# A change to a kernel

A Trainium2 kernel in raw Bass. Each change is traced through the code before it is run; then its result is given, and at the end why.

## The inputs

From the reference program:

~~~python
kernel_name = 'mk_vit_tower_d1_tok_img768_r4_cf57db'
~~~

The reference program's inputs, by name, type and shape:

~~~text
x: float32 [32, 96, 96, 3]
L0_tok_W: float32 [768, 192]
L0_tok_b: float32 [192]
L0_tok_emb_table: float32 [38, 192]
L0_attn_w_qkv: float32 [576, 192]
L0_attn_w_proj: float32 [192, 192]
L0_attn_b_proj: float32 [192]
L0_ffn_ln1_g: float32 [192]
L0_ffn_ln1_b: float32 [192]
L0_ffn_in_proj_w: float32 [576, 192]
L0_ffn_in_proj_b: float32 [576]
L0_ffn_out_proj_w: float32 [192, 192]
L0_ffn_out_proj_b: float32 [192]
L0_ffn_ln2_g: float32 [192]
L0_ffn_ln2_b: float32 [192]
L0_ffn_router_w: float32 [8, 192]
L0_ffn_router_b: float32 [8]
L0_ffn_w1: float32 [8, 192, 768]
L0_ffn_b1: float32 [8, 768]
L0_ffn_w2: float32 [8, 768, 192]
L0_ffn_b2: float32 [8, 192]
~~~

## The kernel

This version passes the check below. Parts that the changes do not touch are left out, as marked.

~~~python
from contextlib import ExitStack
import numpy as np
import concourse.bass as bass
from concourse import mybir
F32 = mybir.dt.float32
F32R = mybir.dt.float32r
ALU = mybir.AluOpType
ACT = mybir.ActivationFunctionType
AX = mybir.AxisListType
IMAGES, GRID, PATCH, D = 32, 6, 16, 192
TOK = GRID * GRID + 1
PADS = 64 - TOK
S = TOK + 1
NB = 3
R = NB * S
T = -(-IMAGES // NB)
FIRST_IMAGE = [min(NB * t, IMAGES - NB) for t in range(T)]
PD = PATCH * PATCH * 3
PC = PD // 128
H, DH = 12, 16
HC, CH = 4, 3
KB = D - 128
ONES = KB
AUG = KB + 7
GROUPS = T * H
ITERS = 6
SLOTS = 2 * ITERS
E, DFF = 8, 768
FC = DFF // 128
EPS = 1e-5
MASK = -(2.0 ** 40)
ROOT = float(np.float32(np.sqrt(PADS)))
C_ID, C_IDW, C_NEG, C_W, C_WINV, C_HALF = 0, 128, 243, 357, 358, 359
C_COLS = 360
def build(nc, patches, pos, consts, aug1, aug2, w_tok, b_tok, row_mask, wqk1, wv1, wproj1, wqk2, wv2,
          wproj2, router, w1, b1, w2, b2, affine, out):
    with ExitStack() as ctx:
        early = ExitStack()
        def sb(name, shape, dtype=F32, stack=ctx):
            return stack.enter_context(nc.sbuf_tensor(name, shape, dtype))
        def psum(name, shape):
            return ctx.enter_context(nc.psum_tensor(name, shape, F32))
        def sem(name):
            return ctx.enter_context(nc.semaphore(name))
        def sems(name, n):
            return [sem(f"{name}{i}") for i in range(n)]
        cst = sb("cst", [128, C_COLS])
        ident = cst[:, C_ID:C_ID + 128]
        idw = cst[0:R, C_IDW:C_IDW + R + 1]
        neg_eye = cst[0:R, C_NEG:C_NEG + R]
        wcol = cst[0:R, C_W:C_W + 1]
        winv = cst[0:R, C_WINV:C_WINV + 1]
        half = cst[0:R, C_HALF:C_HALF + 1]
        wtok = sb("wtok", [128, PC, D])
        btok = sb("btok", [1, D])
        rmask = sb("rmask", [1, R])
        post = sb("post", [R, D])
        wqk = [[sb(f"wqk{l}{k}", [128, 2, CH * 128]) for k in range(2)] for l in range(2)]
        wv = [[sb(f"wv{l}{k}", [128, D]) for k in range(2)] for l in range(2)]
        wo = [[sb(f"wo{l}{k}", [128, D]) for k in range(2)] for l in range(2)]
        wr = [sb(f"wr{k}", [128, E]) for k in range(2)]
        b2t = sb("b2t", [E, D])
        aff = sb("aff", [128, 8])
        b1t = sb("b1t", [128, E, FC])
        pt = sb("pt", [128, PC * R])
        nrm = sb("nrm", [R, D])
        stats = sb("stats", [R, 6])
        mv = sb("mv", [R, 2])
        veps = sb("veps", [R, 1])
        rstd = sb("rstd", [R, 1])
        xta = sb("xta", [128, R])
# ... lines 72 to 85 left out
        avall = sb("avall", [R, GROUPS, DH + 2])
        comball = sb("comball", [R, T, E])
        red = sb("red", [R, 2])
        redall = sb("redall", [R, 2])
        cc = sb("cc", [R, 1])
        cinv = sb("cinv", [R, 1])
        nos = sb("nos", [R, D])
        nrm2 = sb("nrm2", [R, D])
        stats2 = sb("stats2", [R, 6])
        mv2 = sb("mv2", [R, 2])
        veps2 = sb("veps2", [R, 1])
        rstd2 = sb("rstd2", [R, 1])
        aot = [sb(f"aot{k}", [128, R]) for k in range(2)]
        aos = sb("aos", [R, D])
        xps = sb("xps", [R, D])
        xmt = [sb(f"xmt{k}", [128, R]) for k in range(2)]
        lg = sb("lg", [R, 2 * E])
        top8 = sb("top8", [R, 8])
        top2 = sb("top2", [R, 8])
        lrep = sb("lrep", [R, 2 * E])
        sel = sb("sel", [R, E])
        lsh = sb("lsh", [R, E])
        pe8 = sb("pe8", [R, E])
        psel = sb("psel", [R, E])
        psum1 = sb("psum1", [R, 1])
        pinv1 = sb("pinv1", [R, 1])
        cmb = sb("cmb", [R, E])
        cmbt = sb("cmbt", [E, R])
        xm_hi = sb("xm_hi", [128, T * R], F32R)
        xm_lo = sb("xm_lo", [128, T * R], F32R)
        xm_end = sb("xm_end", [128, T * R], F32R)
        hf = [sb(f"hf{k}", [128, NB * R]) for k in range(2)]
        w1t = [[sb(f"w1t{p}{k}", [128, DFF]) for k in range(2)] for p in range(2)]
        w2t = [sb(f"w2t{p}", [128, FC, D]) for p in range(2)]
        gall = sb("gall", [R, GROUPS, R], stack=early)
        X = [sb(f"x_{s}", [R, HC, R], stack=early) for s in range(CH)]
        P = [sb(f"p_{s}", [R, HC, R], stack=early) for s in range(CH)]
        Y = [sb(f"y_{s}", [R, HC, R], stack=early) for s in range(CH)]
        W = [sb(f"w_{s}", [R, HC, R], stack=early) for s in range(CH)]
# ... lines 125 to 132 left out
        inv_bank, f = bank[0:3], bank[3:8]
# ... lines 134 to 143 left out
        q_sb, k_sb, v_sb = sem("q_sb"), sem("k_sb"), sem("v_sb")
        prt_ps, prt_sb, av_sb = sem("prt_ps"), sem("prt_sb"), sem("av_sb")
        dve_step, pool_step = sem("dve_step"), sem("pool_step")
        sc_ps, g_ps = sems("sc_ps", CH), sems("g_ps", CH)
        sub_done, exp_done, pr_done = sems("sub_done", CH), sems("exp_done", CH), sems("pr_done", CH)
        red_done, redall_done, cinv_step = sem("red_done"), sem("redall_done"), sem("cinv_step")
        x_done, x74_done, y_done = sems("x_done", CH), sems("x74_done", CH), sems("y_done", CH)
        p_done, w_done, half_ps = sems("p_done", CH), sems("w_done", CH), sems("half_ps", CH)
        n_ps, nos_sb = sems("n_ps", CH), sems("nos_sb", CH)
        a_not_ps, a_not_sb, a_proj_ps = sem("a_not_ps"), sem("a_not_sb"), sem("a_proj_ps")
        a_var, a_rstd, a_pool, a_step = sem("a_var"), sem("a_rstd"), sem("a_pool"), sem("a_step")
        a_norm, a_xt_ps, a_xt_sb = sem("a_norm"), sem("a_xt_ps"), sem("a_xt_sb")
        a_q_ps, a_k_ps, a_v_ps = sem("a_q_ps"), sem("a_k_ps"), sem("a_v_ps")
        a_q_sb, a_k_sb, a_v_sb = sem("a_q_sb"), sem("a_k_sb"), sem("a_v_sb")
        a_sc_ps, a_sub, a_exp, a_prt_ps, a_prt_sb = sem("a_sc_ps"), sem("a_sub"), sem("a_exp"), sem("a_prt_ps"), sem("a_prt_sb")
        b_av_ps, b_ao, b_aot_ps, b_aot_sb, b_mix_ps = sem("b_av_ps"), sem("b_ao"), sem("b_aot_ps"), sem("b_aot_sb"), sem("b_mix_ps")
        b_xp, b_acc, b_var, b_rstd, b_pool, b_step = sem("b_xp"), sem("b_acc"), sem("b_var"), sem("b_rstd"), sem("b_pool"), sem("b_step")
        b_norm, b_xmt_ps, b_xmt_sb, b_xmall = sem("b_norm"), sem("b_xmt_ps"), sem("b_xmt_sb"), sem("b_xmall")
# ... lines 162 to 172 left out
        y_used = sems("y_used", 4)
        BLOCKS = [(0, 3), (3, 3), (6, 3), (9, 2)]
        Y_USES = [len([j for j in range(T) if j % 4 == b]) for b in range(4)]
        Y_TILES = [[j for k in (b, b + 2) for j in range(BLOCKS[k][0], sum(BLOCKS[k]))] for b in range(2)]
        W1_SPLITS, W2_SPLITS, XM_SPLITS = 4, 2, 4
        started = sem("started")
        primed = [prt_sb, av_sb, v_sb, k_sb, *sub_done, *exp_done, *g_ps, *n_ps, *nos_sb, *x_done, *half_ps,
                  low_done, *gelu_done, *y_ps, *y_used]
        def at(semaphore, count):
            count = count + 1 if any(semaphore is x for x in primed) else count
            return max(count, 0) if isinstance(count, int) else count
        def gate(eng):
            eng.nop(nofuse=True)
        block = ctx.enter_context(nc.Block())
        def heads(b, n, m=HC):
            return b[0:R, 0:m * n].rearrange("p (j n) -> p j n", n=n)
        def rounds(eng, one):
            for g in range(3):
                one(g, True, g >= 1, g >= 2, False)
            with eng.Fori(3, T) as g:
                one(g, True, True, True, True)
            for g in range(T, T + 3):
                one(g, False, g < T + 1, g < T + 2, True)
        def passes(eng, one):
            one(-2, False, False, True)
            one(-1, False, True, True)
            with eng.Fori(0, T - 2) as t:
                one(t, True, True, True)
            one(T - 2, True, True, False)
            one(T - 1, True, False, False)
        class Chain:
            def __init__(self, eng, sem_):
                self.eng, self.sem, self.base, self.n = eng, sem_, 0, 0
            def done(self, ins):
                self.n += 1
                ins.then_inc(self.sem, 1)
            def wait(self):
                self.eng.wait_ge(self.sem, at(self.sem, self.base + self.n))
# ... lines 211 to 235 left out
            def load_expert(e, p):
                sp.dma_start(w1t[p][0][:, :], w1[e, 0:128, :]).then_inc(expert_in[p], 16)
                for half in range(2):
                    sp.dma_start(w1t[p][1][half * KB:(half + 1) * KB, :], w1[e, 128:D, :]).then_inc(expert_in[p], 16)
                sp.dma_start(w2t[p][:, :, :], w2[e, :, :].rearrange("p (c d) -> p c d", c=FC)).then_inc(expert_in[p], 16)
# ... lines 241 to 258 left out
        CONSTS_IN = 16 * 11
        WEIGHTS_IN = 16 * 13
        FIXED = 6
        @block.tensor
        def _(pe):
            mm = nc.tensor.matmul
            def tr(dst, src, n):
                return nc.tensor.transpose(dst, src, ident[0:n, 0:n])
            def to_features(src, b):
                tr(b[:, 0:R], src[:, 0:128], R)
                return tr(b[0:KB, R:2 * R], src[:, 128:D], R)
            def queries_or_keys(q, l, xb, dst):
                w = wqk[l]
                for c in range(CH):
                    mm(dst[:, c * R:(c + 1) * R], w[0][:, q, c * 128:(c + 1) * 128], xta[:, :], start=True, stop=False)
                    last = mm(dst[:, c * R:(c + 1) * R], w[1][0:AUG, q, c * 128:(c + 1) * 128], xb[0:AUG, :],
                              start=False, stop=True)
                return last
            def linear(src, w, k, dst, n=D):
                mm(dst[0:R, 0:n], src[0][:, :], w[0][:, :], start=True, stop=False)
                return mm(dst[0:R, 0:n], src[1][0:k, :], w[1][0:k, :], start=False, stop=True)
            def scores(c, dst):
                return mm(dst[0:R, 0:HC * R], qt[:, c * R:(c + 1) * R], ktm[:, c, :, :].rearrange("p j n -> p (j n)"),
                          start=True, stop=True)
            pe.wait_ge(consts_in, at(consts_in, CONSTS_IN))
            mm(f0[0:R, 0:D], rmask[0:1, :], btok[0:1, :], start=True, stop=True).then_inc(bias_ps, 1)
            def embed(t):
                pe.wait_ge(patches_in, at(patches_in, 16 * (t + 1)))
                for k in range(PC):
                    last = mm(f1[0:R, 0:D], pt[:, k * R:(k + 1) * R], wtok[:, k, :], start=(k == 0), stop=(k == PC - 1))
                last.then_inc(lin_ps, 1)
            def hidden_to_features(t):
                pe.wait_ge(norm_done, at(norm_done, t + 1))
                to_features(nrm, f1).then_inc(xt_ps, 1)
            def keys1(t):
                pe.wait_ge(xt_sb, at(xt_sb, 2 * (t + 1)))
                pe.wait_ge(sub_done[1], at(sub_done[1], t))
                queries_or_keys(1, 0, xtb1, scp[1]).then_inc(k_ps, 1)
            def queries1(t):
                pe.wait_ge(sub_done[2], at(sub_done[2], t))
                queries_or_keys(0, 0, xtb1, scp[2]).then_inc(q_ps, 1)
            def values1(t):
                pe.wait_ge(v_sb, at(v_sb, t))
                linear([xta, xtb1], wv[0], KB, f0).then_inc(v_ps, 1)
            def scores1(t, c):
                if c == 0:
                    pe.wait_ge(q_sb, at(q_sb, t + 1))
                    pe.wait_ge(k_sb, at(k_sb, HC * (t + 1)))
                    pe.wait_ge(sub_done[0], at(sub_done[0], t))
                scores(c, scp[c]).then_inc(sc_ps[c], 1)
            def transpose1(t, c):
                pe.wait_ge(pr_done[c], at(pr_done[c], t + 1))
                pe.wait_ge(prt_sb, at(prt_sb, CH * t + c))
                for j in range(HC):
                    last = mm(btp[0:R, j * (R + 1):(j + 1) * (R + 1)], pr[:, c, j, :], idw, start=True, stop=True)
                last.then_inc(prt_ps, 1)
            def gram(t, c):
                pe.wait_ge(prt_sb, at(prt_sb, CH * t + c + 1))
                pe.wait_ge(av_sb, at(av_sb, CH * t + c))
                if c == 0:
                    pe.wait_ge(v_sb, at(v_sb, t + 1))
                n = R + DH + 1
                for j in range(HC):
                    b = (gp, avp)[j // 2]
                    last = mm(b[0:R, j % 2 * n:(j % 2 + 1) * n], prt[:, c, j, 0:R], prt[:, c, j, :], start=True, stop=True)
                last.then_inc(g_ps[c], 1)
# ... lines 325 to 351 left out
            pe.wait_ge(weights_in, at(weights_in, WEIGHTS_IN))
            def half_step(g, k):
                n = k // 2
                for s in range(CH):
                    if k % 2 == 0:
                        pe.wait_ge(x_done[s], at(x_done[s], 7 * g + n + 1))
                        if n == 0:
                            pe.wait_ge(nos_sb[s], at(nos_sb[s], g))
                        left, right = X[s], X[s]
                    else:
                        pe.wait_ge(p_done[s], at(p_done[s], ITERS * g + n + 1))
                        pe.wait_ge(w_done[s], at(w_done[s], ITERS * g + n + 1))
                        left, right = P[s], W[s]
                    for j in range(HC):
                        last = mm(inv_bank[s][0:R, j * R:(j + 1) * R], left[:, j, :], right[:, j, :], start=True, stop=True)
                    last.then_inc(half_ps[s], 1)
            def apply_inverse(g):
                for s in range(CH):
                    pe.wait_ge(x_done[s], at(x_done[s], 7 * g + 7))
                    for j in range(HC):
                        last = mm(inv_bank[s][0:R, j * DH:(j + 1) * DH], X[s][:, j, :],
                                  avall[:, g * H + (s * HC + j), 0:DH], start=True, stop=True)
                    last.then_inc(n_ps[s], 1)
            def transpose2(t, c):
                pe.wait_ge(a_exp, at(a_exp, CH * t + c + 1))
                for j in range(HC):
                    last = tr(f[2][0:R, j * R:(j + 1) * R], pr[:, c, j, :], R)
                last.then_inc(a_prt_ps, 1)
            def attend(t, c):
                pe.wait_ge(a_prt_sb, at(a_prt_sb, CH * t + c + 1))
                for j in range(HC):
                    last = mm(f[3][0:R, j * (DH + 1):(j + 1) * (DH + 1)], prt[:, c, j, 0:R], v1[:, c * HC + j, :],
                              start=True, stop=True)
                last.then_inc(b_av_ps, 1)
            def stage_a(t, k):
                if k == 0:
                    for s in range(CH):
                        pe.wait_ge(nos_sb[s], at(nos_sb[s], t + 1))
                    pe.wait_ge(b_lg, at(b_lg, t - 1))
                    to_features(nos, f[0]).then_inc(a_not_ps, 1)
                if k == 1:
                    pe.wait_ge(a_not_sb, at(a_not_sb, 2 * (t + 1)))
                    pe.wait_ge(b_xmt_sb, at(b_xmt_sb, 2 * (t - 1)))
                    linear(aot, wo[0], KB + 1, f[1]).then_inc(a_proj_ps, 1)
                if k == 5:
                    pe.wait_ge(a_norm, at(a_norm, t + 1))
                    to_features(nrm, f[0]).then_inc(a_xt_ps, 1)
                if k == 6:
                    pe.wait_ge(a_xt_sb, at(a_xt_sb, 2 * (t + 1)))
                    pe.wait_ge(a_prt_sb, at(a_prt_sb, CH * t))
                    queries_or_keys(0, 1, xtb2, f[2]).then_inc(a_q_ps, 1)
                    pe.wait_ge(b_ao, at(b_ao, CH * t))
                    queries_or_keys(1, 1, xtb2, f[3]).then_inc(a_k_ps, 1)
                if k == 7:
                    pe.wait_ge(a_q_sb, at(a_q_sb, t + 1))
                    linear([xta, xtb2], wv[1], KB + 1, f[2]).then_inc(a_v_ps, 1)
                if k == 8:
                    pe.wait_ge(a_k_sb, at(a_k_sb, HC * (t + 1)))
                    scores(0, f[3]).then_inc(a_sc_ps, 1)
                if k == 9:
                    pe.wait_ge(c_b2, at(c_b2, t - 1))
                    scores(1, f[4]).then_inc(a_sc_ps, 1)
                if k == 10:
                    pe.wait_ge(a_sub, at(a_sub, CH * t + 1))
                    scores(2, f[3]).then_inc(a_sc_ps, 1)
                if k == 11:
                    pe.wait_ge(a_v_sb, at(a_v_sb, t + 1))
                    transpose2(t, 0)
            def stage_b(t, k):
                if k < 2:
                    pe.wait_ge(a_prt_sb, at(a_prt_sb, CH * t + k + 1))
                    transpose2(t, k + 1)
                if k == 1:
                    pe.wait_ge(a_sub, at(a_sub, CH * t + CH))
                    attend(t, 0)
                if k in (2, 3):
                    pe.wait_ge(b_ao, at(b_ao, CH * t + k - 1))
                    attend(t, k - 1)
                if k == 5:
                    pe.wait_ge(b_ao, at(b_ao, CH * (t + 1)))
                    to_features(aos, f[1]).then_inc(b_aot_ps, 1)
                if k == 6:
                    pe.wait_ge(b_aot_sb, at(b_aot_sb, 2 * (t + 1)))
                    linear(aot, wo[1], KB + 1, f[0]).then_inc(b_mix_ps, 1)
                if k == 9:
                    pe.wait_ge(b_norm, at(b_norm, t + 1))
                    to_features(nrm2, f[1]).then_inc(b_xmt_ps, 1)
                if k == 10:
                    pe.wait_ge(b_xmt_sb, at(b_xmt_sb, 2 * (t + 1)))
                    linear(xmt, wr, KB + 1, f[0], E).then_inc(b_router_ps, 1)
            def stage_c(t, k):
                if k == 1:
                    pe.wait_ge(c_cmb, at(c_cmb, t + 1))
                    pe.wait_ge(a_sub, at(a_sub, min(CH * (t + 1) + 2, CH * T) if isinstance(t, int) else CH * (t + 1) + 2))
                    tr(f[4][0:E, 0:R], cmb[:, :], R).then_inc(c_cmbt_ps, 1)
                if k == 2:
                    pe.wait_ge(c_cmbt_sb, at(c_cmbt_sb, t + 1))
                    mm(f[4][0:R, 0:D], cmbt[:, :], b2t[:, :], start=True, stop=True).then_inc(c_b2_ps, 1)
            def one(g, inverse, a, b, c):
                for k in range(SLOTS):
                    if inverse:
                        half_step(g, k)
                    if a:
                        stage_a(g - 1, k)
                    if b:
                        stage_b(g - 2, k)
                    if c:
                        stage_c(g - 3, k)
                if inverse:
                    apply_inverse(g)
            rounds(pe, one)
            pe.wait_ge(b_xmall, at(b_xmall, XM_SPLITS * T))
            pe.wait_ge(c_b2, at(c_b2, T))
            def hidden(e, p, blk):
                t0, nt = BLOCKS[blk]
                cols = slice(t0 * R, (t0 + nt) * R)
                for f in range(FC):
# ... lines 469 to 475 left out
                    mm(dst, w1_hi[p][1][:, w], xm_end[:, cols], start=False, stop=False)
                    mm(dst, w1_hi[p][0][:, w], xm_hi[:, cols], start=False, stop=True).then_inc(h_ps, 1)
            def down(e, p, blk):
                t0, nt = BLOCKS[blk]
# ... lines 480 to 503 left out
        def _(act):
            def copy(dst, src):
                return nc.scalar.activation(dst, src, ACT.Copy)
            def affine_out(dst, src, k, which):
                n = 128 if k == 0 else KB
                c = 4 * k + 2 * which
                return nc.scalar.activation(dst, src, ACT.Identity, bias=aff[0:n, c + 1:c + 2], scale=aff[0:n, c:c + 1])
            def keys_out(src, done):
                for j in range(0, 2):
                    q = slice(32 * j, 32 * j + 32)
                    copy(ktm[q, :, j, :], src[q, 0:CH * R].rearrange("p (c n) -> p c n", n=R)).then_inc(done, 1)
            def by_head(ap):
                return ap.rearrange("p (h d) -> p h d", d=DH)
            def xt_out(t):
                act.wait_ge(xt_ps, at(xt_ps, t + 1))
                copy(xta[:, :], f1[:, 0:R]).then_inc(xt_sb, 1)
                copy(xtb1[0:KB, :], f1[0:KB, R:2 * R]).then_inc(xt_sb, 1)
            def qk_out(t):
                act.wait_ge(k_ps, at(k_ps, t + 1))
                act.wait_ge(fixed, at(fixed, FIXED))
                keys_out(scp[1], k_sb)
                act.wait_ge(q_ps, at(q_ps, t + 1))
                copy(qt[:, :], scp[2][:, 0:CH * R]).then_inc(q_sb, 1)
            def v_out(t):
                act.wait_ge(v_ps, at(v_ps, t + 1))
                act.wait_ge(g_ps[2], at(g_ps[2], t))
                copy(prt[:, :, :, R:R + DH].rearrange("p c j d -> p (c j) d"), by_head(f0[0:R, 0:D])).then_inc(v_sb, 1)
            def exp1(t, c):
                act.wait_ge(sub_done[c], at(sub_done[c], t + 1))
                nc.scalar.activation(pr[:, c], sd[:, c], ACT.Exp, scale=DH ** -0.5).then_inc(exp_done[c], 1)
            def prt_out(t, c):
                act.wait_ge(prt_ps, at(prt_ps, CH * t + c + 1))
                gate(act)
                src = heads(btp, R + 1)
                copy(avall[:, bass.ds(t * H + c * HC, HC), DH + 1:DH + 2], src[:, :, R:R + 1])
                copy(prt[:, c, :, 0:R], src[:, :, 0:R]).then_inc(prt_sb, 1)
            def gram_out(t, c):
                act.wait_ge(g_ps[c], at(g_ps[c], t + 1))
                gate(act)
                for i, b in enumerate((gp, avp)):
                    src = heads(b, R + DH + 1, 2)
                    copy(gall[:, bass.ds(t * H + (c * HC + 2 * i), 2), :], src[:, :, 0:R])
                    last = copy(avall[:, bass.ds(t * H + (c * HC + 2 * i), 2), 0:DH + 1], src[:, :, R:R + DH + 1])
                last.then_inc(av_sb, 1)
# ... lines 548 to 573 left out
            def x74(s, count):
                act.wait_ge(x_done[s], at(x_done[s], count))
                nc.scalar.activation(Y[s][:, :, :], X[s][:, :, :], ACT.Copy, scale=1.75).then_inc(x74_done[s], 1)
            def half_step(g, k):
                n = k // 2
                for s in range(CH):
                    if k % 2 == 0:
                        act.wait_ge(half_ps[s], at(half_ps[s], SLOTS * g + k + 1))
                        copy(P[s][:, :, :], heads(inv_bank[s], R)).then_inc(p_done[s], 1)
                    elif n < ITERS - 1:
                        x74(s, 7 * g + n + 2)
            def features_out(dst, src, done):
                copy(dst[0][:, :], src[:, 0:R]).then_inc(done, 1)
                copy(dst[1][0:KB, :], src[0:KB, R:2 * R]).then_inc(done, 1)
            def affine_out2(dst, src, done, which):
                affine_out(dst[0][:, :], src[:, 0:R], 0, which).then_inc(done, 1)
                affine_out(dst[1][0:KB, :], src[0:KB, R:2 * R], 1, which).then_inc(done, 1)
            def transpose_out(t, c):
                act.wait_ge(a_prt_ps, at(a_prt_ps, CH * t + c + 1))
                copy(prt[:, c, :, 0:R], heads(f[2], R)).then_inc(a_prt_sb, 1)
            def stage_a(t, k):
                if k == 0:
                    act.wait_ge(a_not_ps, at(a_not_ps, t + 1))
                    features_out(aot, f[0], a_not_sb)
                if k == 5:
                    act.wait_ge(a_xt_ps, at(a_xt_ps, t + 1))
                    affine_out2([xta, xtb2], f[0], a_xt_sb, 0)
                if k == 6:
                    act.wait_ge(a_q_ps, at(a_q_ps, t + 1))
                    copy(qt[:, :], f[2][:, 0:CH * R]).then_inc(a_q_sb, 1)
                    act.wait_ge(a_k_ps, at(a_k_ps, t + 1))
                    keys_out(f[3], a_k_sb)
                if k == 7:
                    act.wait_ge(a_v_ps, at(a_v_ps, t + 1))
                    copy(v1[:, :, 0:DH], by_head(f[2][0:R, 0:D])).then_inc(a_v_sb, 1)
                if 9 <= k:
                    c = k - 9
                    act.wait_ge(a_sub, at(a_sub, CH * t + c + 1))
                    nc.scalar.activation(pr[:, c], sd[:, c], ACT.Exp, scale=DH ** -0.5).then_inc(a_exp, 1)
                if k == 11:
                    transpose_out(t, 0)
            def stage_b(t, k):
                if k < 2:
                    transpose_out(t, k + 1)
                if k == 5:
                    act.wait_ge(b_aot_ps, at(b_aot_ps, t + 1))
                    features_out(aot, f[1], b_aot_sb)
                if k == 9:
                    act.wait_ge(b_xmt_ps, at(b_xmt_ps, t + 1))
                    act.wait_ge(b_xmall, at(b_xmall, XM_SPLITS * t))
                    affine_out2(xmt, f[1], b_xmt_sb, 1)
                if k == 11:
                    act.wait_ge(b_lsh, at(b_lsh, t + 1))
                    nc.scalar.activation(pe8[:, :], lsh[:, :], ACT.Exp).then_inc(b_pe8, 1)
            def stage_c(t, k):
                if k == 1:
                    act.wait_ge(c_cmbt_ps, at(c_cmbt_ps, t + 1))
                    copy(cmbt[:, :], f[4][0:E, 0:R]).then_inc(c_cmbt_sb, 1)
            def one(g, inverse, a, b, c):
                if inverse:
# ... lines 634 to 638 left out
                    if a:
                        stage_a(g - 1, k)
                    if b:
                        stage_b(g - 2, k)
                    if c:
                        stage_c(g - 3, k)
                if inverse:
                    for s in range(CH):
                        act.wait_ge(n_ps[s], at(n_ps[s], g + 1))
                        copy(nos[:, s * HC * DH:(s + 1) * HC * DH], inv_bank[s][0:R, 0:HC * DH]).then_inc(nos_sb[s], 1)
            rounds(act, one)
            def gelus(e, blk):
                nt = BLOCKS[blk][1]
                for f in range(FC):
                    i = blk * FC + f
                    act.wait_ge(h_ps, at(h_ps, e * FC * 4 + i + 1))
                    if f == 0:
                        act.wait_ge(y_ps[blk % 2], at(y_ps[blk % 2], e * len(Y_TILES[blk % 2]) + (3 if blk > 1 else 0)))
                    gate(act)
                    nc.scalar.activation(h_hi[blk % 2][:, f, 0:nt * R], h_bank[i % 4][:, 0:nt * R], ACT.Gelu,
                                         bias=b1t[:, e, f:f + 1]).then_inc(high_done, 1)
                    act.wait_ge(low_done, at(low_done, e * FC * 4 + max(i - 1, 0)))
                    gate(act)
                    nc.scalar.activation(hf[i % 2][:, 0:nt * R], h_bank[i % 4][:, 0:nt * R], ACT.Gelu,
                                         bias=b1t[:, e, f:f + 1]).then_inc(gelu_done[i % 4], 1)
# ... lines 664 to 668 left out
        def _(dve):
            V = nc.vector
            def norm_stats(ch, st, m, src, var_sem):
                ch.wait()
                gate(dve)
                ch.done(V.bn_stats(st[:, :], src))
                ch.wait()
                gate(dve)
                V.bn_aggr(m[:, :], st[:, :]).then_inc(var_sem, 1)
            def wide(ap):
                return ap.unsqueeze(2).to_broadcast([R, HC, R])
            def shift(ch, c, src, done):
                ch.done(V.tensor_reduce(mx[:, c, :], heads(src, R), axis=AX.X, op=ALU.max))
                ch.wait()
                V.tensor_tensor(sd[:, c], heads(src, R), wide(mx[:, c, :]), ALU.subtract).then_inc(done, 1)
            def keys_out(src, done):
                for j in range(2, HC):
                    q = slice(32 * j, 32 * j + 32)
                    V.tensor_copy(ktm[q, :, j, :], src[q, 0:CH * R].rearrange("p (c n) -> p c n", n=R)).then_inc(done, 1)
# ... lines 688 to 699 left out
            def front1_a(t):
                dve.wait_ge(lin_ps, at(lin_ps, t + 1))
                c1.done(V.tensor_tensor(hall[:, t, :], f1[0:R, 0:D], post[:, :], ALU.add))
                norm_stats(c1, stats, mv, hall[:, t, :], var_done)
            def front1_b(t):
                dve.wait_ge(rstd_done, at(rstd_done, t + 1))
                V.tensor_scalar(nrm[:, :], hall[:, t, :], mv[:, 0:1], rstd[:, :], ALU.subtract, ALU.mult).then_inc(norm_done, 1)
            def k_out(t):
                dve.wait_ge(k_ps, at(k_ps, t + 1))
                keys_out(scp[1], k_sb)
            def shift1(t, c):
                dve.wait_ge(sc_ps[c], at(sc_ps[c], t + 1))
                dve.wait_ge(exp_done[c], at(exp_done[c], t))
                shift(c1, c, scp[c], sub_done[c])
# ... lines 714 to 728 left out
            PER_PASS = 2 + CH * (1 + 6)
            BEFORE = {-2: 0}
# ... lines 731 to 764 left out
            def half_step(g, k):
                n = k // 2
                for s in range(CH):
                    if k % 2 == 0:
                        dve.wait_ge(p_done[s], at(p_done[s], ITERS * g + n + 1))
                        dve.wait_ge(y_done[s], at(y_done[s], ITERS * g + n + 1))
                        V.scalar_tensor_tensor(W[s][:, :, :], P[s][:, :, :], -0.25, Y[s][:, :, :], ALU.mult, ALU.add)\
                            .then_inc(w_done[s], 1)
                    else:
                        dve.wait_ge(half_ps[s], at(half_ps[s], SLOTS * g + k + 1))
                        V.scalar_tensor_tensor(X[s][:, :, :], X[s][:, :, :], 3.25, heads(inv_bank[s], R), ALU.mult, ALU.add)\
                            .then_inc(x_done[s], 1)
            def shift2(t, c, src):
                dve.wait_ge(a_sc_ps, at(a_sc_ps, CH * t + c + 1))
                shift(ca, c, src, a_sub)
            def attention_out(t, c):
                dve.wait_ge(b_av_ps, at(b_av_ps, CH * t + c + 1))
                av = heads(f[3], DH + 1)
                cb.done(V.reciprocal(zs[:, c, :].unsqueeze(2), av[:, :, DH:DH + 1]))
                cb.wait()
                V.tensor_tensor(aos[:, c * HC * DH:(c + 1) * HC * DH].rearrange("p (j d) -> p j d", d=DH),
                                av[:, :, 0:DH], zs[:, c, :].unsqueeze(2).to_broadcast([R, HC, DH]), ALU.mult).then_inc(b_ao, 1)
            def stage_a(t, k):
                if k == 1:
                    dve.wait_ge(a_proj_ps, at(a_proj_ps, t + 1))
                    ca.done(V.tensor_tensor(hall[:, t, :], hall[:, t, :], f[1][0:R, 0:D], ALU.add))
                    norm_stats(ca, stats, mv, hall[:, t, :], a_var)
                if k == 2:
                    dve.wait_ge(a_rstd, at(a_rstd, 2 * t + 1))
                    ca.done(V.tensor_scalar(uall[:, t, :], hall[:, t, :], mv[:, 0:1], rstd[:, :], ALU.subtract, ALU.mult))
                    norm_stats(ca, stats, mv, uall[:, t, :], a_var)
                if k == 4:
                    dve.wait_ge(a_rstd, at(a_rstd, 2 * t + 2))
                    V.tensor_scalar(nrm[:, :], uall[:, t, :], mv[:, 0:1], rstd[:, :], ALU.subtract, ALU.mult).then_inc(a_norm, 1)
                if k == 6:
                    dve.wait_ge(a_k_ps, at(a_k_ps, t + 1))
                    keys_out(f[3], a_k_sb)
                if k == 8:
                    shift2(t, 0, f[3])
                if k == 9:
                    shift2(t, 1, f[4])
                if k == 10:
                    shift2(t, 2, f[3])
            def stage_b(t, k):
                if k in (1, 2, 3):
                    attention_out(t, k - 1)
                if k == 6:
                    dve.wait_ge(b_mix_ps, at(b_mix_ps, t + 1))
                    V.tensor_tensor(xps[:, :], uall[:, t, :], f[0][0:R, 0:D], ALU.add).then_inc(b_xp, 1)
                    dve.wait_ge(b_xp, at(b_xp, t + 1))
                    norm_stats(cb, stats2, mv2, xps[:, :], b_var)
                if k == 8:
                    dve.wait_ge(b_rstd, at(b_rstd, t + 1))
                    V.tensor_scalar(nrm2[:, :], xps[:, :], mv2[:, 0:1], rstd2[:, :], ALU.subtract, ALU.mult).then_inc(b_norm, 1)
                if k == 11:
                    dve.wait_ge(b_router_ps, at(b_router_ps, t + 1))
                    V.tensor_copy(lg[:, 0:E], f[0][0:R, 0:E]).then_inc(b_lg, 1)
                    dve.wait_ge(b_lg, at(b_lg, t + 1))
                    gate(dve)
                    cb.done(V.max(top8[:, :], lg[:, 0:E]))
                    cb.wait()
                    V.tensor_scalar(lsh[:, :], lg[:, 0:E], top8[:, 0:1], None, ALU.subtract).then_inc(b_lsh, 1)
                    cb.done(V.tensor_copy(top2[:, 0:2], top8[:, 0:2]))
                    cb.done(V.tensor_copy(top2[:, 2:8], lg[:, E:E + 6]))
                    cb.wait()
                    gate(dve)
                    cb.done(V.match_replace(lrep[:, :], top2[:, :], lg[:, :], 3.0e38))
                    cb.wait()
                    cb.done(V.tensor_tensor(sel[:, :], lrep[:, 0:E], lg[:, 0:E], ALU.not_equal))
            def stage_c(t, k):
                if k == 0:
                    cc3 = Chain(dve, c_step)
                    cc3.base = t * 3
                    dve.wait_ge(b_step, at(b_step, (t + 1) * B_STEPS))
                    dve.wait_ge(b_pe8, at(b_pe8, t + 1))
                    cc3.done(V.tensor_tensor(psel[:, :], pe8[:, :], sel[:, :], ALU.mult))
                    cc3.wait()
                    cc3.done(V.tensor_reduce(psum1[:, :], psel[:, :], axis=AX.X, op=ALU.add))
                    cc3.wait()
                    cc3.done(V.reciprocal(pinv1[:, :], psum1[:, :]))
                    cc3.wait()
                    V.tensor_scalar(cmb[:, :], psel[:, :], pinv1[:, :], None, ALU.mult).then_inc(c_cmb, 1)
                    dve.wait_ge(c_cmb, at(c_cmb, t + 1))
                    V.tensor_copy(comball[:, t, :], cmb[:, :])
                if k == 2:
                    dve.wait_ge(c_b2_ps, at(c_b2_ps, t + 1))
                    dve.wait_ge(b_acc, at(b_acc, t + 1))
                    V.tensor_tensor(hall[:, t, :], hall[:, t, :], f[4][0:R, 0:D], ALU.add).then_inc(c_b2, 1)
            A_STEPS, B_STEPS = 1 + 1 + 1 + 1 + CH, CH + 1 + 5
            def one(g, inverse, a, b, c):
                ca.base, ca.n, cb.base, cb.n = (g - 1) * A_STEPS, 0, (g - 2) * B_STEPS, 0
                if inverse:
                    for s in range(CH):
                        dve.wait_ge(n_ps[s], at(n_ps[s], g))
                        V.tensor_scalar(X[s][:, :, :], gall[:, bass.ds(g * H + s * HC, HC), :], cinv[:, :], None, ALU.mult)\
                            .then_inc(x_done[s], 1)
                for k in range(SLOTS):
                    if inverse:
                        half_step(g, k)
                    if a:
                        stage_a(g - 1, k)
                    if b:
                        stage_b(g - 2, k)
                    if c:
                        stage_c(g - 3, k)
                assert not a or ca.n == A_STEPS
                assert not b or cb.n == B_STEPS
            rounds(dve, one)
            dve.wait_ge(c_b2, at(c_b2, T))
            def lows(e, blk):
                n = BLOCKS[blk][1] * R
                for f in range(FC):
                    i = blk * FC + f
                    dve.wait_ge(gelu_done[i % 4], at(gelu_done[i % 4], e * FC + i // 4 + 1))
                    V.tensor_tensor(h_lo[blk % 2][:, f, 0:n], hf[i % 2][:, 0:n], h_hi[blk % 2][:, f, 0:n], ALU.subtract)\
                        .then_inc(low_done, 1)
            def add(e, blk):
                b = blk % 2
                for j in range(BLOCKS[blk][0], sum(BLOCKS[blk])):
# ... lines 884 to 904 left out
        def _(pool):
            G = nc.gpsimd
# ... lines 907 to 910 left out
            def inv_sqrt(var_sem, m, ve, rs, count, step, done):
                pool.wait_ge(var_sem, at(var_sem, count))
                gate(pool)
                G.tensor_scalar(ve[:, :], m[:, 1:2], EPS, None, ALU.add).then_inc(step, 1)
                pool.wait_ge(step, at(step, count))
                G.tensor_tensor(rs[:, :], ve[:, :], half, ALU.pow).then_inc(done, 1)
            with pool.Fori(0, T) as t:
                inv_sqrt(var_done, mv, veps, rstd, t + 1, pool_step, rstd_done)
            pool.wait_ge(red_done, at(red_done, 1))
            G.partition_all_reduce(redall[:, :], red[:, :], R, bass.bass_isa.ReduceOp.max).then_inc(redall_done, 1)
            eye = neg_eye.unsqueeze(1).to_broadcast([R, HC, R])
            def finish_y(g, n):
                for s in range(CH):
                    pool.wait_ge(x74_done[s], at(x74_done[s], ITERS * g + n + 1))
                    G.tensor_tensor(Y[s][:, :, :], Y[s][:, :, :], eye, ALU.add).then_inc(y_done[s], 1)
            def stage_a(t, k):
                if k == 2:
                    for n in range(2):
                        inv_sqrt(a_var, mv, veps, rstd, 2 * t + n + 1, a_pool, a_rstd)
            def stage_b(t, k):
                if k == 6:
                    inv_sqrt(b_var, mv2, veps2, rstd2, t + 1, b_pool, b_rstd)
                    pool.wait_ge(b_xp, at(b_xp, t + 1))
                    G.tensor_tensor(hall[:, t, :], hall[:, t, :], xps[:, :], ALU.add).then_inc(b_acc, 1)
                if k == 10:
                    pool.wait_ge(b_xmt_sb, at(b_xmt_sb, 2 * (t + 1)))
                    cols = bass.ds(t * R, R)
                    gate(pool)
                    G.tensor_copy(xm_hi[:, cols], xmt[0][:, :]).then_inc(b_xmall, 1)
                    G.tensor_copy(xm_end[0:KB, cols], xmt[1][0:KB, :]).then_inc(b_xmall, 1)
                    pool.wait_ge(b_xmall, at(b_xmall, XM_SPLITS * t + 2))
                    G.tensor_tensor(xm_lo[:, cols], xmt[0][:, :], xm_hi[:, cols], ALU.subtract).then_inc(b_xmall, 1)
                    pool.wait_ge(b_xmall, at(b_xmall, XM_SPLITS * t + 3))
                    G.tensor_tensor(xm_end[KB:2 * KB, cols], xmt[1][0:KB, :], xm_end[0:KB, cols], ALU.subtract).then_inc(b_xmall, 1)
                    pool.wait_ge(b_xmall, at(b_xmall, XM_SPLITS * t + 4))
            def split_w1(i, p):
                pool.wait_ge(expert_in[p], at(expert_in[p], 64 * (i + 1)))
                gate(pool)
                G.tensor_copy(w1_hi[p][0][:, :], w1t[p][0][:, :]).then_inc(w1_split[p], 1)
                G.tensor_copy(w1_hi[p][1][:, :], w1t[p][1][:, :]).then_inc(w1_split[p], 1)
                pool.wait_ge(w1_split[p], at(w1_split[p], W1_SPLITS * i + 2))
                for k, n in ((0, 128), (1, KB)):
                    G.tensor_tensor(w1_lo[p][k][:, :], w1t[p][k][0:n, :], w1_hi[p][k][0:n, :], ALU.subtract).then_inc(w1_split[p], 1)
            def split_w2(i, p):
                high, low = w2_hl[p][:, :, 0:D], w2_hl[p][:, :, D:2 * D]
                G.tensor_copy(high, w2t[p][:, :, :]).then_inc(w2_split[p], 1)
                pool.wait_ge(w2_split[p], at(w2_split[p], W2_SPLITS * i + 1))
                G.tensor_tensor(low, w2t[p][:, :, :], high, ALU.subtract).then_inc(w2_split[p], 1)
            def one(g, inverse, a, b, c):
                if inverse:
                    finish_y(g, 0)
                for k in range(SLOTS):
                    if inverse and k % 2 == 1 and k < SLOTS - 1:
                        finish_y(g, k // 2 + 1)
                    if a:
                        stage_a(g - 1, k)
                    if b:
                        stage_b(g - 2, k)
                    if k == 7 and not inverse and a:
                        for s in range(CH):
                            pool.wait_ge(n_ps[s], at(n_ps[s], T))
                        split_w1(0, 0)
                    if k == 0 and not inverse and not a and b:
                        split_w2(0, 0)
            rounds(pool, one)
            split_w1(0, 1)
            split_w2(0, 1)
            with pool.Fori(1, E // 2) as i:
                for p in range(2):
                    for b in range(2):
                        pool.wait_ge(y_ps[b], at(y_ps[b], (2 * i + p - 1) * len(Y_TILES[b])))
                    split_w1(i, p)
                    split_w2(i, p)
def kernel(**inputs):
# ... lines 985 to 1014 left out
    def qk_layout(w, bias):
        o = np.zeros((128 + AUG, 2, H, 32), f)
        for q in range(2):
            o[0:D, q, :, 0:DH] = w[q * D:(q + 1) * D].T.reshape(D, H, DH)
            if bias is not None:
                o[D, q, :, 0:DH] = bias[q * D:(q + 1) * D].reshape(H, DH)
            for b in range(NB):
                o[D + 1 + NB * q + b, q, :, DH + b] = 1
        return o.reshape(128 + AUG, 2, H * 32)
    def with_bias(w, bias):
        o = np.zeros((w.shape[1] + 1, w.shape[0]), f)
        o[:-1] = w.T
        o[-1] = bias
        return o
# ... lines 1029 to 1049 left out
    aps = {k: nc.dram_tensor(k, v.shape, F32, kind="ExternalInput").ap() for k, v in arrays.items()}
    out = nc.dram_tensor("out", (IMAGES, TOK, D), F32, kind="ExternalOutput").ap()
# ... lines 1052 to 1055 left out
~~~

## The check

Each version is built for the chip and then run in the instruction-level simulator with its race detector on. The run must end, and the outputs must be finite and agree with the reference within bounds. A version can fail by a data race, a semaphore race, a deadlock, NaN or inf, wrong values, a read of memory that it has not written, or a refusal by the build. The simulator fills memory that was never written with NaN and refuses most reads of bytes that still belong to an earlier tile.

## Change 1, to the kernel above

~~~diff
--- before.py
+++ after.py
@@ -36,6 +36,7 @@
           wproj2, router, w1, b1, w2, b2, affine, out):
     with ExitStack() as ctx:
         early = ExitStack()
+        first = ExitStack()
         def sb(name, shape, dtype=F32, stack=ctx):
             return stack.enter_context(nc.sbuf_tensor(name, shape, dtype))
         def psum(name, shape):
@@ -51,18 +52,27 @@
         wcol = cst[0:R, C_W:C_W + 1]
         winv = cst[0:R, C_WINV:C_WINV + 1]
         half = cst[0:R, C_HALF:C_HALF + 1]
-        wtok = sb("wtok", [128, PC, D])
-        btok = sb("btok", [1, D])
-        rmask = sb("rmask", [1, R])
-        post = sb("post", [R, D])
-        wqk = [[sb(f"wqk{l}{k}", [128, 2, CH * 128]) for k in range(2)] for l in range(2)]
-        wv = [[sb(f"wv{l}{k}", [128, D]) for k in range(2)] for l in range(2)]
+        wqk_2 = [sb(f"wqk1{k}", [128, 2, CH * 128]) for k in range(2)]
+        wv_2 = [sb(f"wv1{k}", [128, D]) for k in range(2)]
+        wtok = sb("wtok", [128, PC, D], stack=first)
+        btok = sb("btok", [1, D], stack=first)
+        rmask = sb("rmask", [1, R], stack=first)
+        post = sb("post", [R, D], stack=first)
+        pt = sb("pt", [128, PC * R], stack=first)
+        wqk = [[sb(f"wqk0{k}", [128, 2, CH * 128], stack=first) for k in range(2)], wqk_2]
+        wv = [[sb(f"wv0{k}", [128, D], stack=first) for k in range(2)], wv_2]
+        first.close()
+        XF = [sb(f"xf_{s}", [R, HC, R]) for s in range(CH)]
+        xm_hi = sb("xm_hi", [128, T * R], F32R)
+        xm_lo = sb("xm_lo", [128, T * R], F32R)
+        nos = sb("nos", [R, D])
+        nrm2 = sb("nrm2", [R, D])
+        aos = sb("aos", [R, D])
         wo = [[sb(f"wo{l}{k}", [128, D]) for k in range(2)] for l in range(2)]
         wr = [sb(f"wr{k}", [128, E]) for k in range(2)]
         b2t = sb("b2t", [E, D])
         aff = sb("aff", [128, 8])
         b1t = sb("b1t", [128, E, FC])
-        pt = sb("pt", [128, PC * R])
         nrm = sb("nrm", [R, D])
         stats = sb("stats", [R, 6])
         mv = sb("mv", [R, 2])
@@ -89,14 +99,11 @@
         redall = sb("redall", [R, 2])
         cc = sb("cc", [R, 1])
         cinv = sb("cinv", [R, 1])
-        nos = sb("nos", [R, D])
-        nrm2 = sb("nrm2", [R, D])
         stats2 = sb("stats2", [R, 6])
         mv2 = sb("mv2", [R, 2])
         veps2 = sb("veps2", [R, 1])
         rstd2 = sb("rstd2", [R, 1])
         aot = [sb(f"aot{k}", [128, R]) for k in range(2)]
-        aos = sb("aos", [R, D])
         xps = sb("xps", [R, D])
         xmt = [sb(f"xmt{k}", [128, R]) for k in range(2)]
         lg = sb("lg", [R, 2 * E])
@@ -111,8 +118,6 @@
         pinv1 = sb("pinv1", [R, 1])
         cmb = sb("cmb", [R, E])
         cmbt = sb("cmbt", [E, R])
-        xm_hi = sb("xm_hi", [128, T * R], F32R)
-        xm_lo = sb("xm_lo", [128, T * R], F32R)
         xm_end = sb("xm_end", [128, T * R], F32R)
         hf = [sb(f"hf{k}", [128, NB * R]) for k in range(2)]
         w1t = [[sb(f"w1t{p}{k}", [128, DFF]) for k in range(2)] for p in range(2)]
@@ -149,7 +154,7 @@
         red_done, redall_done, cinv_step = sem("red_done"), sem("redall_done"), sem("cinv_step")
         x_done, x74_done, y_done = sems("x_done", CH), sems("x74_done", CH), sems("y_done", CH)
         p_done, w_done, half_ps = sems("p_done", CH), sems("w_done", CH), sems("half_ps", CH)
-        n_ps, nos_sb = sems("n_ps", CH), sems("nos_sb", CH)
+        n_ps, nos_sb = sem("n_ps"), sem("nos_sb")
         a_not_ps, a_not_sb, a_proj_ps = sem("a_not_ps"), sem("a_not_sb"), sem("a_proj_ps")
         a_var, a_rstd, a_pool, a_step = sem("a_var"), sem("a_rstd"), sem("a_pool"), sem("a_step")
         a_norm, a_xt_ps, a_xt_sb = sem("a_norm"), sem("a_xt_ps"), sem("a_xt_sb")
@@ -176,7 +181,7 @@
         Y_TILES = [[j for k in (b, b + 2) for j in range(BLOCKS[k][0], sum(BLOCKS[k]))] for b in range(2)]
         W1_SPLITS, W2_SPLITS, XM_SPLITS = 4, 2, 4
         started = sem("started")
-        primed = [prt_sb, av_sb, v_sb, k_sb, *sub_done, *exp_done, *g_ps, *n_ps, *nos_sb, *x_done, *half_ps,
+        primed = [prt_sb, av_sb, v_sb, k_sb, *sub_done, *exp_done, *g_ps, *x_done, *half_ps,
                   low_done, *gelu_done, *y_ps, *y_used]
         def at(semaphore, count):
             count = count + 1 if any(semaphore is x for x in primed) else count
@@ -355,8 +360,6 @@
                 for s in range(CH):
                     if k % 2 == 0:
                         pe.wait_ge(x_done[s], at(x_done[s], 7 * g + n + 1))
-                        if n == 0:
-                            pe.wait_ge(nos_sb[s], at(nos_sb[s], g))
                         left, right = X[s], X[s]
                     else:
                         pe.wait_ge(p_done[s], at(p_done[s], ITERS * g + n + 1))
@@ -365,13 +368,13 @@
                     for j in range(HC):
                         last = mm(inv_bank[s][0:R, j * R:(j + 1) * R], left[:, j, :], right[:, j, :], start=True, stop=True)
                     last.then_inc(half_ps[s], 1)
-            def apply_inverse(g):
+            def apply_inverse(t):
                 for s in range(CH):
-                    pe.wait_ge(x_done[s], at(x_done[s], 7 * g + 7))
-                    for j in range(HC):
-                        last = mm(inv_bank[s][0:R, j * DH:(j + 1) * DH], X[s][:, j, :],
-                                  avall[:, g * H + (s * HC + j), 0:DH], start=True, stop=True)
-                    last.then_inc(n_ps[s], 1)
+                    pe.wait_ge(x_done[s], at(x_done[s], 7 * t + 7))
+                    for h in range(s * HC, (s + 1) * HC):
+                        last = mm(f[1][0:R, h * DH:(h + 1) * DH], XF[s][:, h - s * HC, :],
+                                  avall[:, bass.ds(t * H + h, 1), 0:DH].rearrange("p g n -> p (g n)"), start=True, stop=True)
+                last.then_inc(n_ps, 1)
             def transpose2(t, c):
                 pe.wait_ge(a_exp, at(a_exp, CH * t + c + 1))
                 for j in range(HC):
@@ -385,13 +388,14 @@
                 last.then_inc(b_av_ps, 1)
             def stage_a(t, k):
                 if k == 0:
-                    for s in range(CH):
-                        pe.wait_ge(nos_sb[s], at(nos_sb[s], t + 1))
+                    pe.wait_ge(b_xmt_sb, at(b_xmt_sb, 2 * (t - 1)))
+                    apply_inverse(t)
+                if k == 1:
+                    pe.wait_ge(nos_sb, at(nos_sb, t + 1))
                     pe.wait_ge(b_lg, at(b_lg, t - 1))
                     to_features(nos, f[0]).then_inc(a_not_ps, 1)
-                if k == 1:
+                if k == 2:
                     pe.wait_ge(a_not_sb, at(a_not_sb, 2 * (t + 1)))
-                    pe.wait_ge(b_xmt_sb, at(b_xmt_sb, 2 * (t - 1)))
                     linear(aot, wo[0], KB + 1, f[1]).then_inc(a_proj_ps, 1)
                 if k == 5:
                     pe.wait_ge(a_norm, at(a_norm, t + 1))
@@ -457,8 +461,6 @@
                         stage_b(g - 2, k)
                     if c:
                         stage_c(g - 3, k)
-                if inverse:
-                    apply_inverse(g)
             rounds(pe, one)
             pe.wait_ge(b_xmall, at(b_xmall, XM_SPLITS * T))
             pe.wait_ge(c_b2, at(c_b2, T))
@@ -593,6 +595,9 @@
                 copy(prt[:, c, :, 0:R], heads(f[2], R)).then_inc(a_prt_sb, 1)
             def stage_a(t, k):
                 if k == 0:
+                    act.wait_ge(n_ps, at(n_ps, t + 1))
+                    copy(nos[:, :], f[1][0:R, 0:D]).then_inc(nos_sb, 1)
+                if k == 1:
                     act.wait_ge(a_not_ps, at(a_not_ps, t + 1))
                     features_out(aot, f[0], a_not_sb)
                 if k == 5:
@@ -642,10 +647,6 @@
                         stage_b(g - 2, k)
                     if c:
                         stage_c(g - 3, k)
-                if inverse:
-                    for s in range(CH):
-                        act.wait_ge(n_ps[s], at(n_ps[s], g + 1))
-                        copy(nos[:, s * HC * DH:(s + 1) * HC * DH], inv_bank[s][0:R, 0:HC * DH]).then_inc(nos_sb[s], 1)
             rounds(act, one)
             def gelus(e, blk):
                 nt = BLOCKS[blk][1]
@@ -772,7 +773,8 @@
                             .then_inc(w_done[s], 1)
                     else:
                         dve.wait_ge(half_ps[s], at(half_ps[s], SLOTS * g + k + 1))
-                        V.scalar_tensor_tensor(X[s][:, :, :], X[s][:, :, :], 3.25, heads(inv_bank[s], R), ALU.mult, ALU.add)\
+                        new = XF[s] if k == SLOTS - 1 else X[s]
+                        V.scalar_tensor_tensor(new[:, :, :], X[s][:, :, :], 3.25, heads(inv_bank[s], R), ALU.mult, ALU.add)\
                             .then_inc(x_done[s], 1)
             def shift2(t, c, src):
                 dve.wait_ge(a_sc_ps, at(a_sc_ps, CH * t + c + 1))
@@ -785,11 +787,11 @@
                 V.tensor_tensor(aos[:, c * HC * DH:(c + 1) * HC * DH].rearrange("p (j d) -> p j d", d=DH),
                                 av[:, :, 0:DH], zs[:, c, :].unsqueeze(2).to_broadcast([R, HC, DH]), ALU.mult).then_inc(b_ao, 1)
             def stage_a(t, k):
-                if k == 1:
+                if k == 2:
                     dve.wait_ge(a_proj_ps, at(a_proj_ps, t + 1))
                     ca.done(V.tensor_tensor(hall[:, t, :], hall[:, t, :], f[1][0:R, 0:D], ALU.add))
                     norm_stats(ca, stats, mv, hall[:, t, :], a_var)
-                if k == 2:
+                if k == 3:
                     dve.wait_ge(a_rstd, at(a_rstd, 2 * t + 1))
                     ca.done(V.tensor_scalar(uall[:, t, :], hall[:, t, :], mv[:, 0:1], rstd[:, :], ALU.subtract, ALU.mult))
                     norm_stats(ca, stats, mv, uall[:, t, :], a_var)
@@ -855,11 +857,10 @@
                 ca.base, ca.n, cb.base, cb.n = (g - 1) * A_STEPS, 0, (g - 2) * B_STEPS, 0
                 if inverse:
                     for s in range(CH):
-                        dve.wait_ge(n_ps[s], at(n_ps[s], g))
                         V.tensor_scalar(X[s][:, :, :], gall[:, bass.ds(g * H + s * HC, HC), :], cinv[:, :], None, ALU.mult)\
                             .then_inc(x_done[s], 1)
                 for k in range(SLOTS):
-                    if inverse:
+                    if inverse and k < SLOTS - 1:
                         half_step(g, k)
                     if a:
                         stage_a(g - 1, k)
@@ -867,6 +868,8 @@
                         stage_b(g - 2, k)
                     if c:
                         stage_c(g - 3, k)
+                if inverse:
+                    half_step(g, SLOTS - 1)
                 assert not a or ca.n == A_STEPS
                 assert not b or cb.n == B_STEPS
             rounds(dve, one)
@@ -924,9 +927,8 @@
                     pool.wait_ge(x74_done[s], at(x74_done[s], ITERS * g + n + 1))
                     G.tensor_tensor(Y[s][:, :, :], Y[s][:, :, :], eye, ALU.add).then_inc(y_done[s], 1)
             def stage_a(t, k):
-                if k == 2:
-                    for n in range(2):
-                        inv_sqrt(a_var, mv, veps, rstd, 2 * t + n + 1, a_pool, a_rstd)
+                if k in (2, 3):
+                    inv_sqrt(a_var, mv, veps, rstd, 2 * t + k - 1, a_pool, a_rstd)
             def stage_b(t, k):
                 if k == 6:
                     inv_sqrt(b_var, mv2, veps2, rstd2, t + 1, b_pool, b_rstd)
@@ -967,8 +969,7 @@
                     if b:
                         stage_b(g - 2, k)
                     if k == 7 and not inverse and a:
-                        for s in range(CH):
-                            pool.wait_ge(n_ps[s], at(n_ps[s], T))
+                        pool.wait_ge(n_ps, at(n_ps, T))
                         split_w1(0, 0)
                     if k == 0 and not inverse and not a and b:
                         split_w2(0, 0)
~~~

### Trace

1. The diff, in order.
 - A new stack `first` is added. `wtok, btok, rmask, post, pt`, `wqk[0]` and `wv[0]` go on it; layer 2's `wqk_2, wv_2` are allocated before it.
 - After `first.close()` come `XF`, `xm_hi`, `xm_lo`, `nos`, `nrm2`, `aos`, then `wo` and the rest.
 - `n_ps` and `nos_sb` become single semaphores and leave `primed`.
 - PE: the `nos_sb` wait goes. `apply_inverse` reads `XF`, writes `f[1]`, and runs at stage_a k=0. Transpose moves to k=1, projection to k=2.
 - ACT: one `nos` copy at k=0, `features_out` at k=1.
 - DVE: the last half step writes `XF`, after the slot-11 stages. The `n_ps` wait goes, and norm slots move to 2 and 3.
 - Pool: the two `inv_sqrt` calls split over k=2 and 3, and one `n_ps` wait guards `split_w1`.

2. Does any DMA-loaded constant now lie under a new tensor? R = 3·38 = 114, T = 11. The `first` bytes per partition are 4608 + 768 + 456 + 768 + 2736 + 6144 + 1536 = 17016. The successors are 3·1824 + 2·5016 + 3·768 = 17808. Rounding each up to 32 or 64 bytes keeps the second larger. `wo` therefore starts past everything in `first`, and an early load of `wo` cannot hit `wv[0]`. `wqk_2` lies below. Total use falls, since 17016 bytes are released and only 5472 are new.

3. Who still reads `first` bytes when the successors are written? `XF` (0 to 5472) covers `wtok`, `btok` and part of `rmask`, read by PE in the first phase. DVE writes `XF` after `half_ps[s]` reaches `SLOTS*g+12` plus the prime, which PE raises long after those matmuls; the Trainium skill's TensorE page states that matmuls complete in program order. `xm_hi` (5472 to 10488) covers the rest of `rmask`, `post`, `pt` and the start of `wqk[0]`. Pool writes it after `b_xmt_sb`, which follows `b_xmt_ps` (PE) and `b_norm` (DVE), so both PE's and DVE's earlier reads are behind it. `xm_lo` covers `wqk[0]`, along the same chain. `nos` is written by ACT after `n_ps` from PE, and `nrm2` by DVE after PE-dependent waits. Loads into these buffers were awaited by the PE that consumed them, as far as printed.

4. Are the new tensors written before being read? `XF[s][:, :, :]` is written in full by DVE. `nos[:, :]` is written in full from `f[1][0:R, 0:D]`. The twelve matmuls fill columns 0 to 191 (h·16), 768 bytes in one bank. Operands are fp32 on partitions 0 to 113. `avall[:, bass.ds(t * H + h, 1), 0:DH]` with a size-1 group merged gives [114, 16], the same bytes as before. Each matmul has start and stop set, and their columns are disjoint, so clearing bits harms nothing.

5. Does PE read the right inverse? For t=0, round 1, PE first passes `half_step(1,0)` on `x_done` 8, then 7. For t=5, the values are 43, then 42. For t=10 in round 11, with no half step, it waits for 77, the last increment. Primes add one to each. The 7th increment of a round is the `XF` write, so the data is present.

6. Can `XF` be overwritten while `apply_inverse` reads it? The next `XF` write, in round g, waits for `half_ps` at slot 11 of round g. PE issued `apply_inverse(g-1)` at slot 0 of that round, and completion is in order. Closed by that increment.

7. Does the dropped DVE `n_ps` wait expose `X`? DVE rewrites `X[s]` at the head of round g. PE's last reads are slot 10 of round g-1, before `half_ps` slot 11. ACT's last `x74` feeds `y_done`, then `w_done`, then that same `half_ps`. DVE's own read was the `XF` instruction; the Vector page has a queued operation start only after the pipe empties, so a later write does not overtake an earlier read. `gall` is only read.

8. Does the dropped `nos_sb` wait expose `inv_bank`? ACT no longer reads it for `nos`. Slot 0 of round g waits for `x_done` 7g+1, raised after DVE read slot 11's result. ACT's `P` reads are covered by `p_done`.

9. Is `f[1]` free at k=0? Its previous user is `stage_b(t-2, 9)`, read by ACT into `xmt`. `b_xmt_sb` at 2(t-1) covers it: 2 for t=2, 18 for t=10, and clamped to 0 for t=0. The projection of t-1 was read by DVE before `a_norm`. For t=0, round 0's `p_done` and `x_done` place ACT and DVE past the first phase. The k=2 projection follows `nos_sb` at t+1, waited at k=1. `stage_b` k=5 needs `b_ao` at 3(t'+1), raised by DVE at k=3, after its k=2 read of `f[1]`. No bank conflict remains there.

10. `f[0]`: the k=1 transpose waits for `b_lg` t-1; k=5 rewrites it after `a_not_sb`, waited at k=2; `stage_b` k=6 follows the k=6 wait on `a_xt_sb`. `nos` is rewritten by ACT only after the next `n_ps`, which follows PE's transpose. `aot` at k=1 follows `a_not_ps`, after the previous mix matmul.

11. Does a cycle arise? Slot 0: PE half step, then inverse; ACT copies `P`, then waits `n_ps`. Slot 1: PE issues `half_ps` before waiting `nos_sb`; ACT's `x74` needs DVE's slot 1, which needs only that `half_ps`. Slot 2: DVE waits `a_proj_ps`; PE needs `a_not_sb` from ACT slot 1. Pool slot 2 serves `a_var` 2t+1. DVE slot 3 does its half step, then waits `a_rstd` 2t+1; Pool slot 3 does `finish_y(g,2)`, whose `x74` needs that half step, then serves 2t+2. DVE slot 4 waits `a_rstd` 2t+2. No edge runs backwards.

12. Does delaying DVE's last half step block slot 11? `stage_b` k=11 needs `b_router_ps` from PE slot 10. No PE or ACT wait in slot 11 uses the seventh `x_done`. `ca.n` still totals 2+2+3 = 7 and `cb.n` is untouched, so the assertions hold.

13. Are unprimed counts consistent? `n_ps` and `nos_sb` are waited at t+1 with one increment per tile. Pool waits `n_ps` ≥ 11 at round 11, k=7. That increment follows the last `x_done`, hence the last uses of `gall, X, P, Y, W`, whose bytes `w1_hi` and its companions may take. Uses in the omitted lines cannot be seen.

14. Weighing: every removed wait has a replacement in the chain, and the arithmetic is unchanged. The riskiest access is `XF` and its neighbours over first-phase weights, closed by `half_ps` at slot 11 and by 17808 exceeding 17016. The `f[1]` reuse is closed by the `b_xmt_sb` wait. The forecast is a pass; residual doubt lies in omitted lines.

Verdict before the run: it passes the check (chance of passing: 86 in 100).

### Result

The version failed with a data race.

~~~text
RaceCondition: Single-core race (core 0)
WRITE(x_0) without proper synchronization with prior op READ(x_0) which is DVE instruction #411, but this WRITE is only synchronized with DVE instructions through #410.
Prior Instruction I-4187 : DVE TensorScalarPtr wait:S[half_ps0]>=13 out=[dt.float32@xf_0_set:[[456, 114], [1, 456]]] in=[dt.float32@x_0_set:[[456, 114], [1, 456]], 3.25, dt.float32@bank0_set:[[512, 114], [1, 456]]] op0=AluOpType.mult reverse0=False op1=AluOpType.add reverse1=False apply_transpose=False is_tensor_scalar_addr=False is_scalar_tensor_tensor=True is_tensor_tensor_scan=False negate_second_output=False  update:S[x_done0]++1
Current Instruction I-4192 : DVE TensorScalarPtr out=[dt.float32@x_0_set:[[456, 114], [1, 456]]] in=[dt.float32@gall_set+1368:[[15048, 114], [1, 456]], dt.float32@cinv_set:[[1, 114], [1, 1]]] op0=AluOpType.mult reverse0=False op1=AluOpType.bypass reverse1=False apply_transpose=False is_tensor_scalar_addr=False is_scalar_tensor_tensor=False is_tensor_tensor_scan=False negate_second_output=False  update:S[x_done0]++1
~~~

## Trying a fix

I-4187 is the last half step of round 0: `half_ps0` at 13 is `SLOTS*0+11+1` plus the prime. It reads `x_0` and writes `xf_0`. I-4192 rewrites `x_0` at the head of round 1: offset 1368 in `gall` is 12·114. Both are DVE instructions, and nothing between them waits for the first; #411 is that read. Step 7 let queue order stand for completion. The deleted `dve.wait_ge(n_ps[s], at(n_ps[s], g))` had followed PE's wait for the seventh `x_done`, so it also covered this read. A repair can make DVE wait for that seventh increment. `n_ps` now comes from slot 0 of the next round, so restoring that wait would deadlock; `x_done[s]` at `7 * g` serves. The one line mends all three `s` and every round.

~~~diff
--- before.py
+++ after.py
@@ -858,4 +858,5 @@
                 if inverse:
                     for s in range(CH):
+                        dve.wait_ge(x_done[s], at(x_done[s], 7 * g))
                         V.tensor_scalar(X[s][:, :, :], gall[:, bass.ds(g * H + s * HC, HC), :], cinv[:, :], None, ALU.mult)\
                             .then_inc(x_done[s], 1)
~~~

In round 1 the wait asks for 7 plus the prime, 8, which only the increment of the `XF` write completes; in round 0 it asks for the prime alone. DVE has issued that write already, so no cycle arises, and later increments come behind the wait. It takes the old wait's place and adds no storage. The remaining risk is a second race behind the first, in the overlaid weights or the moved slots, partly resting on omitted lines. Chance of passing: 86 in 100.

The patched version passed the check.

The pass confirms that the missing order was DVE against its own last half step, and that the count 7g brings no deadlock. It shows nothing of hardware, as the patched version was not run on a chip. The added wait cures the fault the check named and orders only what it must: each head waits for its own `X[s]` read. The move of the inverse to `XF` and `f[1]` stays whole, and the printed code shows no other place to mend.

## Why change 1 failed

The deciding rule is the race detector's: an earlier DVE instruction counts as finished for a later DVE instruction only through a semaphore wait or an explicit drain. Before the change that proof came back to DVE by way of PE and `n_ps[s]`.

On a chip, harm is unlikely. The Trainium skill's VectorE page says the next operation starts after the pipe empties, except that one not held starts earlier; its measured stale cases are reads after writes and vanish with one intervening operation. Here the half steps of s = 1 and 2 intervene. The page measures no write-after-read (not run).

The trace in hindsight. Step 7 went wrong. It listed the right pair, the `XF` instruction's read of `X` and the head's rewrite, then closed it with "a queued operation start only after the pipe empties, so a later write does not overtake an earlier read". The page cited also says that an operation that is not held starts earlier and that the drain is not a data-visibility fence, and the check includes a race detector.

The printed code showed the gap. After `half_step(g, SLOTS - 1)` came the next head with no `wait_ge`, while the same DVE code elsewhere waits on its own semaphores, as in `dve.wait_ge(c_cmb, at(c_cmb, t + 1))` and `ch.wait()`. The patched version does the same with `x_done[s]`.

Step 14's "every removed wait has a replacement in the chain" is false for the same reason. Step 8's conclusion stands: `x_done` at 7g+1 cannot be met without the previous round's seventh increment, so its order rests on a count.

To carry over. When a cross-engine wait is removed, check whether it also led back to the waiting engine's own earlier read or write of a buffer it now rewrites, or to its own earlier write of a buffer it now reads. Under this race detector, queue order on DVE does not replace that semaphore.
